# A change to a kernel

A Trainium2 kernel in raw Bass. Each change is traced through the code before it is run; then its result is given, and at the end why.

## The kernel

This version passes the check below. Parts that the changes do not touch are left out, as marked.

~~~python
from contextlib import ExitStack
import numpy as np
import concourse.bass as bass
from concourse import mybir
ALU = mybir.AluOpType
ACT = mybir.ActivationFunctionType
AX_X = mybir.AxisListType.X
F32 = mybir.dt.float32
F32R = mybir.dt.float32r
P = 128
MASKED = -1e30
class Shapes:
# ... lines 13 to 45 left out
def xattn_ffn_kernel(nc, x, ctx_1024, Wk, Wv, bv, Wq, bq, Wo, bo,
# ... lines 47 to 49 left out
    D = sh.d
    NT, KT, TAIL, NKEYS = sh.tiles, sh.ktiles, sh.tail, sh.keys
    DEPTH = wqkv.shape[0]
    INNER = wqkv.shape[2] // 3
    HD = q_scale.shape[1]
    H = INNER // HD
    HID = sh.hid
    WIN = HD
# ... lines 58 to 60 left out
    PAIRS = NT // 2
    HALVES = 2
    UNITS = PAIRS * HALVES
    HK = KT // HALVES
# ... lines 65 to 70 left out
    G = 2
    NG = (HK + G) // G
# ... lines 73 to 85 left out
    def merges_at(u):
        if u == UNITS - 1:
            return PAIRS - 1
        return u // HALVES - 1 if u and u % HALVES == 0 else None
# ... lines 90 to 95 left out
    for u in range(UNITS):
        for g in range(NG):
            if g in exp_late:
                exps.append((u, *exp_late[g]))
            if g in exp_steps and u + 1 < UNITS:
                exps.append((u + 1, *exp_steps[g]))
    exp_at = {e: i for i, e in enumerate(exps)}
    RING = 4
    N_UNITS = DEPTH * NT
    GT = 4
    NG_F = NT // GT
# ... lines 107 to 112 stand in the diff
        def sb(name, shape, dt=F32, stack=ctx):
            return stack.enter_context(nc.sbuf_tensor(name, shape, dt))
        psum = ctx.enter_context(nc.psum_tensor("psum", [P, 8, 512], F32))
        x_sb = sb("x_sb", [P, NT, D])
        y_sb = [sb(f"y{l}", [P, NT, D]) for l in range(DEPTH)]
        mat = sb("mat", [P, 3, P])
        ident, down, edge = mat[:, 0, :], mat[:, 1, :], mat[:, 2, :]
        stats = sb("stats", [P, NT, 6])
        mv = sb("mv", [P, NT, 2])
        rstd = sb("rstd", [P, NT, 1])
        minus_half = sb("minus_half", [P, 2 * H])
        first = ExitStack()
        with first:
            a = lambda name, shape, dt=F32: sb(name, shape, dt, first)
            keyT = a("keyT", [P, 2, NKEYS], F32R)
            qh = a("qh", [P, 2, NT * P], F32R)
            qT = a("qT", [P, NT * P])
            w4 = a("w4", [P, 4, D])
            S0 = a("S0", [P, 2, hkeys[-1]])
            EARLY = 4 * (2 * NKEYS + 3 * NT * P + 4 * D + 2 * hkeys[-1])
# ... lines 133 to 149 left out
            oh = a("oh", [P, HALVES, 2, D])
            mmin = a("mmin", [P, 2])
            al = a("al", [P, HALVES, 2])
# ... lines 153 to 159 left out
        def f(name, shape, dt=F32):
            taken_bytes[0] += 4 * int(np.prod(shape[1:]))
            return sb(name, shape, dt, second)
        wqkv_sb = f("wqkv_sb", [P, DEPTH, 3 * INNER])
        rotl = f("rotl", [P, DEPTH, NT, 2, 2, HD])
        sc_b = f("sc_b", [P, 2, DEPTH, HD])
        mask = f("mask", [P, 2, WIN + P])
        mask_r = f("mask_r", [P, 2, WIN + P], F32R)
# ... lines 168 to 174 stand in the diff
        ra = f("ra", [P, 2, 2, H, HD])
        rb = f("rb", [P, 2, H, HD])
        ss = f("ss", [P, 2 * H])
        rinv = f("rinv", [P, 2, 2 * H])
        r8 = f("r8", [P, 3, H])
        kn = f("kn", [P, H, HD])
        qTh = f("qTh", [P, 2, H // 2, P])
        v_sb = f("v_sb", [P, VS, INNER])
        assert taken_bytes[0] <= EARLY, (taken_bytes[0], EARLY)
        hT = [hT0, f("hT1", [P, WIN + NT * P + 4])]
        wo_sb = f("wo_sb", [P, DEPTH, INNER // P, D])
# ... lines 186 to 192 stand in the diff
        nb = f("nb", [P, 2, H])
        z = f("z", [P, 2, H])
        rz = f("rz", [P, H])
        prob = f("prob", [P, 2, H // 2, WIN + P])
        ptA = f("ptA", [P, 2, H // 2, P])
        ptB = f("ptB", [WIN, 2, H // 2, WIN])
        o_sb = f("o_sb", [P, H, HD])
        oT = f("oT", [P, INNER // P, P])
        y1 = [f(f"yatt{l}", [P, NT, D]) for l in range(DEPTH)]
# ... lines 202 to 209 left out
        gl = f("gl", [P, NBLK, GT * P])
        mid = f("mid", [P, NBLK, GT * P])
        assert taken_bytes[0] <= LATE
        ld_x, ld_w, ld_t, ld_m, ld_b = (sem(s) for s in ("ld_x", "ld_w", "ld_t", "ld_m", "ld_b"))
        LOADS = 5
        ld_c = [sem(f"ld_c{i}") for i in range(LOADS)]
        ld_s, ld_bq = sem("ld_s"), sem("ld_bq")
        stored = sem("stored")
        norm_parts = [slice(0, NT // 2), slice(NT // 2, NT), slice(0, NT - 2), slice(NT - 2, NT)]
        ld_qkv, ld_g, ld_k, ld_wo, ld_f = (sem(s) for s in ("ld_qkv", "ld_g", "ld_k", "ld_wo", "ld_f"))
        half_set = sem("half_set")
        dve_link, act_link, pool_link = sem("dve_link"), sem("act_link"), sem("pool_link")
        var_ready, rstd_ready, xn_ready = sem("var_ready"), sem("rstd_ready"), sem("xn_ready")
        pre_pe, pre_act = sem("pre_pe"), sem("pre_act")
        q_low, bvr_ready, bias_made = sem("q_low"), sem("bvr_ready"), sem("bias_made")
        x_turned, x_moved, q_made, q_high = sem("x_turned"), sem("x_moved"), sem("q_made"), sem("q_high")
        ct_ready, ct_high, ct_low = sem("ct_ready"), sem("ct_high"), sem("ct_low")
        vh_ready, vl_ready = sem("vh_ready"), sem("vl_ready")
        scores_ready, scores_moved = sem("scores_ready"), sem("scores_moved")
        max_ready, prob_ready = sem("max_ready"), sem("prob_ready")
        ring_ready, high_ready, ring_done = sem("ring_ready"), sem("high_ready"), sem("ring_done")
        pv_done, accb_ready, acc_read = sem("pv_done"), sem("accb_ready"), sem("acc_read")
        alpha_in, alpha_ready = sem("alpha_in"), sem("alpha_ready")
# ... lines 233 to 238 stand in the diff
        f_vp = [sem(f"f_vp{i}") for i in range(VS)]
        f_sq, f_ss, f_rinv, f_rab, f_rsum, f_kn, f_r8 = (
            sem(s) for s in ("f_sq", "f_ss", "f_rinv", "f_rab", "f_rsum", "f_kn", "f_r8"))
        f_qT, f_kT, f_qT_moved, f_kT_moved = (sem(s) for s in ("f_qT", "f_kT", "f_qT_moved", "f_kT_moved"))
        a_s, a_nb, a_p, a_t, a_tb, a_tA, a_tB, a_o, a_on, a_oT, a_oTm, a_wo, a_y1 = (
            sem(s) for s in ("a_s", "a_nb", "a_p", "a_t", "a_tb", "a_tA", "a_tB", "a_o", "a_on", "a_oT", "a_oTm",
                             "a_wo", "a_y1"))
        m_left = sem("m_left")
        m_sh, m_h2, m_var, m_rs, m_hn, m_hT, m_h2T, m_w1, m_gelu, m_mid, m_w2, m_y = (
            sem(s) for s in ("m_sh", "m_h2", "m_var", "m_rs", "m_hn", "m_hT", "m_h2T", "m_w1", "m_gelu",
# ... lines 249 to 254 left out
        FFN_LOADS = 2 + DEPTH * (3 * NBLK + 2)
        G_LOADS = 3 * DEPTH
        @block.sync
        def _(sp):
            sp.dma_start(x_sb[:, :, :], x_tok).then_inc(ld_x, 16)
            sp.dma_start(ident, mats[:, 0, :]).then_inc(ld_m, 16)
# ... lines 261 to 263 left out
            def load_weight(i, w):
                sp.dma_start(w4[:, i, :], w).then_inc(ld_w, 16)
# ... lines 266 to 269 left out
            sp.dma_start(bqc[:, :], bq.rearrange("(p a) -> p a", a=1)).then_inc(ld_bq, 16)
            load_weight(2, Wv)
            load_context(1)
            sp.dma_start(bvc[:, :], bv.rearrange("(p a) -> p a", a=1)).then_inc(ld_b, 16)
            sp.dma_start(bob[:, :], bo.rearrange("(a d) -> a d", a=1).broadcast_to([P, D])).then_inc(ld_b, 16)
            for i in range(2, LOADS):
                load_context(i)
            sp.dma_start(rawt[0:TAIL, :], ctx_1024[0, KT * P:NKEYS, :]).then_inc(ld_t, 16)
            sp.dma_start(mat[:, 1:3, :], mats[:, 1:3, :]).then_inc(ld_s, 16)
            sp.wait_ge(scores_ready, UNITS * 2 * CH)
            sp.dma_start(wqkv_sb[:, :, :], wqkv.rearrange("l p n -> p l n")).then_inc(ld_qkv, 16)
            for l in range(DEPTH):
                sp.dma_start(rotl[:, l, :, :, :, :],
                             rot_tab.rearrange("p t (c k d) -> p t c k d", c=2, k=2)).then_inc(ld_g, 16)
                for i, s in enumerate((q_scale, k_scale)):
                    sp.dma_start(sc_b[:, i, l, :], s[l:l + 1, :].broadcast_to([P, HD])).then_inc(ld_g, 16)
            sp.dma_start(mask[:, :, :], mask_tab).then_inc(ld_k, 16)
            sp.wait_ge(pv_done, UNITS * NG)
            sp.dma_start(wo_sb[:, :, :, :], wo.rearrange("l (c p) n -> p l c n", p=P)).then_inc(ld_wo, 16)
# ... lines 289 to 301 stand in the diff
                    sp.wait_ge(a_o, 2 * (n - VS + 2))
                sp.dma_start(v_prev[:, n % VS, :], v_sb[WIN:2 * WIN, n % VS, :]).then_inc(f_vp[n % VS], 16)
            for g in range(NT // GT):
                sp.wait_ge(x_out, g + 1)
                sp.dma_start(out_tok[:, g * GT:(g + 1) * GT, :], x_sb[:, g * GT:(g + 1) * GT, :]).then_inc(stored, 16)
            sp.wait_ge(stored, 16 * (NT // GT))
# ... lines 308 to 311 left out
        def cross_tensor(pe):
# ... lines 313 to 354 left out
            def scores(u, j, c):
# ... lines 356 to 360 left out
                rows = slice((2 * p + j) * P, (2 * p + j + 1) * P)
# ... lines 362 to 382 left out
            def weigh(u, g):
# ... lines 384 to 397 left out
                m.then_inc(pv_done, 1)
# ... lines 399 to 411 left out
            for u in range(UNITS):
                for g in range(NG):
                    turn(u, g)
                    if u and g == 3:
                        output(u - 1)
# ... lines 417 to 432 stand in the diff
                weigh(u, NG - 2)
                weigh(u, NG - 1)
        def last_output(pe):
            pe.wait_ge(acc_read, UNITS)
# ... lines 437 to 439 left out
        def place(n):
            return divmod(n, NT)
        def is_unit(n):
            return 0 <= n < N_UNITS
        def group_from(n, lag):
            m = n - lag
            return m // GT - 1 if m > 0 and m % GT == 0 and m // GT - 1 < DEPTH * NG_F else None
# ... lines 447 to 458 stand in the diff
                front.append(("shift", group_from(n, 0)))
        fat = {e: i for i, e in enumerate(front)}
        taken = {"yT": f_hT, "q": f_q_moved, "k": f_k_moved, "v": f_v_moved, "qT": f_qT_moved, "kT": f_kT_moved,
                 "w2": m_y, "hn": m_h2T, "shift": m_h2}
        def front_bank(kind, n):
            return fat[kind, n] % 2
        def enter_front(pe, kind, n):
            i = fat[kind, n]
            if i >= 2:
                before, m = front[i - 2]
                pe.wait_ge(taken[before], m + 1)
            return psum[:, i % 2, :]
# ... lines 471 to 477 stand in the diff
            pe.transpose(b[:, 0:P], y_sb[l][:, t, :], ident).then_inc(f_yT, 1)
        def project(pe, n):
            l, t = place(n)
            if n == 0:
                pe.wait_ge(ld_qkv, 16)
            pe.wait_ge(f_hT, n + 1)
            h = hT[l][:, WIN + t * P:WIN + (t + 1) * P]
            for i, (kind, made) in enumerate((("q", f_q), ("k", f_k), ("v", f_v))):
                b = enter_front(pe, kind, n)
                pe.matmul(b[:, 0:INNER], h, wqkv_sb[:, l, i * INNER:(i + 1) * INNER], start=True, stop=True)\
                  .then_inc(made, 1)
        def turn_qk(pe, n):
            pe.wait_ge(f_rsum, n + 1)
            b = enter_front(pe, "qT", n)
            for a_ in range(H // 2):
                m = pe.transpose(b[:, a_ * P:(a_ + 1) * P],
                                 ra[:, n % 2, 0, 2 * a_:2 * a_ + 2, :].rearrange("p h d -> p (h d)"), ident)
# ... lines 495 to 503 left out
        def att_scores(pe, n, hg):
# ... lines 505 to 514 left out
            for b in range(2):
                rows = slice(b * HD, (b + 1) * HD)
# ... lines 517 to 535 left out
        def att_weigh(pe, n, hg):
# ... lines 537 to 545 left out
            elif hg == 0:
                pe.wait_ge(accb_ready, UNITS)
            for e in range(H // 2):
# ... lines 549 to 551 left out
                if t:
                    m = pe.matmul(psum[0:WIN, 7, hd * HD:(hd + 1) * HD], ptB[:, hg, e, :],
                                  v_prev[:, (n - 1) % VS, hd * HD:(hd + 1) * HD], start=False, stop=True,
                                  skip_group_check=True)
# ... lines 556 to 576 left out
        def shift(pe, k):
            l, g = divmod(k, NG_F)
            if k == 0:
                pe.wait_ge(ld_f, 16 * FFN_LOADS)
# ... lines 581 to 596 left out
        def hidden(pe, k):
            l = k // NG_F
            pe.wait_ge(m_h2T, k + 1)
            done = min((k + 1) * GT + 2, N_UNITS)
            pe.wait_ge(a_on, done)
            pe.wait_ge(a_y1, min(done, (k + 1) * GT + 1))
            for i, (kind, b) in enumerate(wborder):
                if i >= 2:
                    pe.wait_ge(m_gelu if kind else m_mid, k * NBLK + b)
                c0, w = blk[b]
                pe.matmul(psum[0:w, 6 + i % 2, :], wbsb[:, l, kind * HID + c0:kind * HID + c0 + w],
                          h2T[:, :], start=True, stop=True).then_inc(m_w1, 1)
        def feed_out(pe, k):
            l = k // NG_F
            pe.wait_ge(m_mid, (k + 1) * NBLK)
            bank = enter_front(pe, "w2", k)
# ... lines 613 to 648 stand in the diff
                    out_proj(pe, n - 1)
                if is_unit(n):
                    att_weigh(pe, n, 0)
                    att_weigh(pe, n, 1)
                if group_from(n, 0) is not None:
                    shift(pe, group_from(n, 0))
        @block.scalar
        def _(act):
# ... lines 657 to 666 left out
            def values_high(i):
                if i < LOADS:
                    act.wait_ge(ld_c[i], 16)
                    ts = slice(i * piece, (i + 1) * piece)
                    act.copy(vals[:, 0, ts, :], raw[:, ts, :]).then_inc(vh_ready, 1)
# ... lines 672 to 693 left out
            def high(u, g):
                act.wait_ge(ring_ready, at["T", u, g] + 1)
                k = u * NG + g
                if k >= RING:
                    act.wait_ge(pv_done, k - RING + 1)
                tiles = group(u % HALVES, g)
                rows = tiles[0][1]
# ... lines 701 to 717 left out
            def acc_b(u):
                act.wait_ge(pv_done, (u + 1) * NG)
# ... lines 720 to 722 left out
            def alphas(p):
                act.wait_ge(alpha_in, p + 1)
                act.activation(al[:, :, :], al[:, :, :], ACT.Exp).then_inc(alpha_ready, 1)
            def key_move(n):
                act.wait_ge(f_k, n + 1)
                if n:
                    act.wait_ge(f_rab, n)
                act.copy(qk[:, 1, :, :], psum[:, front_bank("k", n), :].rearrange("p (h d) -> p h d", h=H))\
                   .then_inc(f_k_moved, 1)
            def squares(n):
# ... lines 733 to 736 left out
                act.activation(sq[:, :, :], qk[:, :, :, :].rearrange("p k h d -> p (k h) d"), ACT.Square).then_inc(f_sq, 1)
            def qk_turned(n):
# ... lines 739 to 745 left out
                if n >= NT:
                    act.wait_ge(a_s, 2 * min(n - NT + 2, NT))
# ... lines 748 to 783 left out
            def hn_turned(k):
                l = k // NG_F
                act.wait_ge(m_hT, k + 1)
                if k:
                    act.wait_ge(m_w1, 2 * NBLK * k)
                act.activation(h2T[:, :], psum[:, front_bank("hn", k), :], ACT.Identity, bias=lnc[:, 1, l:l + 1],
                               scale=lnc[:, 0, l:l + 1]).then_inc(m_h2T, 1)
            def gates(k):
                l = k // NG_F
                if k:
                    act.wait_ge(m_mid, k * NBLK)
                for b, (c0, w) in enumerate(blk):
                    act.wait_ge(m_w1, 2 * NBLK * k + 2 * b + 1)
# ... lines 797 to 800 left out
            for u in range(UNITS):
                for g in range(NG):
                    high(u, g)
                    if g in exp_late:
# ... lines 805 to 832 stand in the diff
                    turned_a(n, 0)
                if is_unit(n + 1):
# ... lines 835 to 840 stand in the diff
                    squares(n + 2)
                if group_from(n, 0) is not None:
                    shifted(group_from(n, 0))
        @block.gpsimd
        def _(pool):
# ... lines 846 to 850 left out
            powers(0, norm_parts[0])
            powers(1, norm_parts[1])
            for i in range(LOADS):
                ts = slice(i * piece, (i + 1) * piece)
                pool.wait_ge(vh_ready, i + 1)
                pool.tensor_tensor(vals[:, 1, ts, :], raw[:, ts, :], vals[:, 0, ts, :].bitcast(F32), ALU.subtract)\
# ... lines 857 to 865 left out
            hh = HD // 2
            for l in range(DEPTH):
                for k in range(2):
                    r = rotl[:, l, :, 0, k, :]
                    m = pool.tensor_tensor(r, r, sc_b[:, k, l, :].unsqueeze(1).broadcast_to([P, NT, HD]), ALU.mult)
                    for e in range(2):
                        r = rotl[:, l, :, 1, k, e * hh:(e + 1) * hh]
                        m = pool.tensor_tensor(r, r, sc_b[:, k, l, (1 - e) * hh:(2 - e) * hh].unsqueeze(1)
                                               .broadcast_to([P, NT, hh]), ALU.mult)
                m.then_inc(rot_ready, 1)
            def rotate(n):
                pool.wait_ge(f_rab, n + 1)
                pool.tensor_tensor(ra[:, n % 2, :, :, :], ra[:, n % 2, :, :, :], rb[:, :, :, :], ALU.add).then_inc(f_rsum, 1)
                pool.wait_ge(f_ss, n + 1)
                if n >= 2:
                    pool.wait_ge(f_kn, n - 1)
                pool.tensor_tensor(rinv[:, n % 2, :], ss[:, :], minus_half[:, :], ALU.pow).then_inc(f_rinv, 1)
            def left_half(k):
# ... lines 884 to 887 left out
                pool.tensor_copy(h2[:, :, 0:HD], y1[l][:, g * GT:(g + 1) * GT, 0:HD]).then_inc(m_left, 1)
                pool.wait_ge(m_var, k + 1)
                pool.tensor_tensor(frs[:, :], fve[:, :], minus_half[:, 0:GT], ALU.pow).then_inc(m_rs, 1)
            for n in range(-2, LAST_STEP):
# ... lines 892 to 897 stand in the diff
        @block.vector
        def _(dve):
            links = [0]
            def link(ins):
# ... lines 902 to 920 stand in the diff
            def context_low(i):
                c0, w = 512 * i, min(512, NKEYS - 512 * i)
                dve.wait_ge(ct_high, i + 1)
                dve.tensor_tensor(keyT[:, 1, c0:c0 + w], psum[:, 4 + i % 4, 0:w], keyT[:, 0, c0:c0 + w].bitcast(F32),
                                  ALU.subtract).then_inc(ct_low, 1)
            def query_low(b):
                cols = slice(b * 512, (b + 1) * 512)
                dve.wait_ge(q_high, b + 1)
                dve.scalar_tensor_tensor(qh[:, 1, cols], psum[:, b, :], bqk, qh[:, 0, cols].bitcast(F32),
                                         ALU.add, ALU.subtract).then_inc(q_low, 1)
            dve.wait_ge(ld_x, 16)
            norm_stats(0)
            norm_stats(1)
            dve.wait_ge(ld_b, 32)
            dve.tensor_copy(bvr[:, :], bvc[:, 0:1].broadcast_to([P, P])).then_inc(bvr_ready, 1)
            normalise(0).then_inc(xn_ready, 1)
            context_low(0)
            normalise(1).then_inc(xn_ready, 1)
            dve.wait_ge(pre_act, 2)
            dve.tensor_tensor(bob[:, :], psum[:, 1, D:2 * D], bob[:, :], ALU.add).then_inc(bias_made, 1)
# ... lines 941 to 947 left out
            def move_scores(u, j, c):
# ... lines 949 to 955 left out
                if u >= HALVES:
                    dve.wait_ge(ring_done, at["T", u - HALVES, NG - 1] + 1)
# ... lines 958 to 969 left out
                if c == CH - 1:
                    link(dve.tensor_reduce(nmax[:, u, j:j + 1], cmax[:, u, j, :], AX_X, ALU.max))
                    dve.tensor_scalar(nmax[:, u, j:j + 1], nmax[:, u, j:j + 1], -1.0, None, ALU.mult).then_inc(max_ready, 1)
# ... lines 973 to 987 left out
            def acc_a(u):
# ... lines 989 to 992 left out
                dve.tensor_tensor(uT[:, :], psum[:, 6, 256:512], uT[:, :], ALU.add).then_inc(acc_read, 1)
            def move_output(u):
# ... lines 995 to 1002 left out
                dve.wait_ge(moved, at["O", u, 0] + 1 if u < UNITS - 1 else 1)
            def merge_in(p):
# ... lines 1005 to 1007 left out
                link(dve.tensor_tensor(mmin[:, :], nmax[:, u0, :], nmax[:, u1, :], ALU.min))
                for h, u in ((0, u0), (1, u1)):
                    m = dve.tensor_tensor(al[:, h, :], mmin[:, :], nmax[:, u, :], ALU.subtract)
                m.then_inc(alpha_in, 1)
            def merge_weights(p):
                u0, u1 = HALVES * p, HALVES * p + 1
                dve.wait_ge(alpha_ready, p + 1)
                for h, u in ((0, u0), (1, u1)):
                    dve.wait_ge(prob_ready, exp_at[u, 1, CH - 1] + 1)
                    m = dve.tensor_reduce(zs[:, h, :], zpart[:, u, :, :], AX_X, ALU.add)
                link(m)
                link(dve.tensor_tensor(zs[:, :, :], zs[:, :, :], al[:, :, :], ALU.mult))
                link(dve.tensor_tensor(zt[:, :], zs[:, 0, :], zs[:, 1, :], ALU.add))
                link(dve.reciprocal(zt[:, :], zt[:, :]))
# ... lines 1022 to 1034 stand in the diff
            def h_turn(n):
                l, t = place(n)
                dve.wait_ge(f_yT, n + 1)
                c = WIN + t * P
                dve.tensor_copy(hT[l][0:HD, c:c + P], psum[0:HD, front_bank("yT", n), 0:P])
                dve.tensor_copy(hT[l][HD:D, c + 1:c + 1 + P], psum[HD:D, front_bank("yT", n), 0:P]).then_inc(f_hT, 1)
            def query_move(n):
                dve.wait_ge(f_q, n + 1)
                if n:
                    dve.wait_ge(f_sq, n)
                dve.tensor_copy(qk[:, 0, :, :], psum[:, front_bank("q", n), :].rearrange("p (h d) -> p h d", h=H))\
                   .then_inc(f_q_moved, 1)
            def value_move(n):
                dve.wait_ge(f_v, n + 1)
                if n >= VS:
# ... lines 1050 to 1056 stand in the diff
                dve.wait_ge(f_q_moved, n + 1)
                dve.wait_ge(f_k_moved, n + 1)
                if n:
# ... lines 1060 to 1084 stand in the diff
                dve.tensor_tensor(kn[:, :, :], ra[:, n % 2, 1, :, :],
                                  rinv[:, n % 2, H:2 * H].unsqueeze(2).broadcast_to([P, H, HD]), ALU.mult).then_inc(f_kn, 1)
            def maxima(n, hg):
                i = 2 * n + hg
                dve.wait_ge(a_s, i + 1)
                q = H // 2
                if i >= 4:
                    dve.wait_ge(a_p, i - 3)
                link(dve.tensor_reduce(mx[:, hg * q:(hg + 1) * q].rearrange("p (e b) -> p b e", b=2),
                                       psum[:, 2 + 2 * hg:4 + 2 * hg, 0:2 * (WIN + P)].rearrange("p a (h k) -> p a h k", h=2),
                                       AX_X, ALU.max))
                dve.wait_ge(f_r8, n + 1)
                dve.scalar_tensor_tensor(nb[:, n % 2, hg * q:(hg + 1) * q], mx[:, hg * q:(hg + 1) * q], -1.0,
                                         r8[:, n % 3, hg * q:(hg + 1) * q], ALU.mult, ALU.mult).then_inc(a_nb, 1)
                dve.wait_ge(a_nb, i + 1)
            def turned_b(n, hg):
                l, t = place(n)
                if t:
                    dve.wait_ge(a_tb, moved_b(2 * n + hg))
                    if n >= 2:
                        dve.wait_ge(a_o, 2 * (n - 1) + hg + 1)
                    dve.tensor_copy(ptB[:, hg, :, :], psum[0:WIN, 3 + 2 * hg, 0:H // 2 * WIN].rearrange("p (a t) -> p a t", t=WIN))\
                       .then_inc(a_tB, 1)
            def o_norm(n):
# ... lines 1109 to 1113 left out
                dve.tensor_tensor(o_sb[:, :, :], psum[:, 7, :].rearrange("p (h d) -> p h d", h=H),
                                  rz[:, :].unsqueeze(2).broadcast_to([P, H, HD]), ALU.mult).then_inc(a_on, 1)
                dve.wait_ge(a_on, n + 1)
            def add_att(n):
                l, t = place(n)
                dve.wait_ge(a_wo, n + 1)
                dve.tensor_tensor(y1[l][:, t, :], psum[:, 6, 0:D], y_sb[l][:, t, :], ALU.add).then_inc(a_y1, 1)
            def group_stats(k):
# ... lines 1122 to 1127 left out
                link(m)
                for s in range(GT):
                    m = dve.bn_aggr(fmv[:, s, :], fstats[:, s, :])
                link(m)
                dve.tensor_scalar(fve[:, :], fmv[:, :, 1], EPS, None, ALU.add).then_inc(m_var, 1)
            def group_norm(k):
# ... lines 1134 to 1136 left out
                for s in range(GT):
                    m = dve.tensor_scalar(hn[:, s, :], h2[:, s, :], fmv[:, s, 0:1], frs[:, s:s + 1],
                                          ALU.subtract, ALU.mult)
                m.then_inc(m_hn, 1)
                dve.wait_ge(m_hn, k + 1)
            def gated(k):
# ... lines 1143 to 1148 stand in the diff
                    dve.scalar_tensor_tensor(mid[0:w, b, :], psum[0:w, 7, :],
                                             b1c[0:w, l, 0, b:b + 1], gl[0:w, b, :], ALU.add, ALU.mult).then_inc(m_mid, 1)
            def add_feed(k):
                l, g = divmod(k, NG_F)
                ts = slice(g * GT, (g + 1) * GT)
                fed = psum[:, front_bank("w2", k), :].rearrange("p (s d) -> p s d", d=D)
                dve.wait_ge(m_w2, k + 1)
                if l + 1 < DEPTH:
                    dve.tensor_tensor(y_sb[l + 1][:, ts, :], fed, y1[l][:, ts, :], ALU.add).then_inc(m_y, 1)
                else:
                    dve.tensor_tensor(last[:, :, :], fed, y1[l][:, ts, :], ALU.add).then_inc(m_y, 1)
                    dve.wait_ge(m_y, k + 1)
                    dve.tensor_tensor(x_sb[:, ts, :], x_sb[:, ts, :], last[:, :, :], ALU.add).then_inc(x_out, 1)
                    dve.wait_ge(x_out, g + 1)
# ... lines 1163 to 1166 left out
            for u in range(UNITS):
                for g in range(NG):
                    low(u, g)
                    if u == 0 and g == 9:
                        link(dve.tensor_tensor(x_sb[:, :, :], x_sb[:, :, :],
# ... lines 1172 to 1235 stand in the diff
                if is_unit(n + 2):
                    square_sums(n + 2)
                if is_unit(n):
# ... lines 1239 to 1245 stand in the diff
                    normalise(3).then_inc(y0_ready, 1)
                if group_from(n, 0) is not None:
                    group_stats(group_from(n, 0))
_INS = ['x', 'ctx_1024', 'L0_xattn_Wk', 'L0_xattn_Wv', 'L0_xattn_bv', 'L0_xattn_Wq', 'L0_xattn_bq', 'L0_xattn_Wo',
        'L0_xattn_bo', 'L0_ffn_wqkv', 'L0_ffn_q_scale', 'L0_ffn_k_scale', 'L0_ffn_wo', 'L0_ffn_ln_g', 'L0_ffn_ln_b',
        'L0_ffn_w1', 'L0_ffn_b1', 'L0_ffn_w2', 'L0_ffn_b2']
_OUTS = [((1, 1024, 128), 'float32')]
def kernel(**inputs):
# ... lines 1254 to 1262 left out
    for name, a in given.items():
        arrays[f"in_{name}_dram"] = a
        args.append(nc.dram_tensor(f"in_{name}_dram", a.shape, _mybir.dt.from_np(a.dtype), kind="ExternalInput").ap())
    for i, (shape, dtype) in enumerate(_OUTS):
        dt = _mybir.dt.from_np(_np.dtype(dtype))
        args.append(nc.dram_tensor(f"out_{i}_dram", shape, dt, kind="ExternalOutput").ap())
# ... lines 1269 to 1272 left out
~~~

## The check

Each version is built for the chip and then run in the instruction-level simulator with its race detector on. The run must end, and the outputs must be finite and agree with the reference within bounds. A version can fail by a data race, a semaphore race, a deadlock, NaN or inf, wrong values, a read of memory that it has not written, or a refusal by the build. The simulator fills memory that was never written with NaN and refuses most reads of bytes that still belong to an earlier tile. The race detector takes semaphore waits and drains, with what follows from them, as order. Queue order serves between TensorE's matmuls and transposes, except in the row-tile case below; on another engine it does not order a compute instruction's write after an earlier compute instruction's read, whatever the distance. It also counts as data races, when nothing orders them, two engines on one PSUM bank and 32-partition quadrant, reads included; two matmuls from different row tiles of one tiling mode into one bank and quadrant; and two Pool instructions in which different Q7 cores both read or both write the same 16 partitions, the cores being counted from each operand's start partition. A wait on an engine's compute instruction covers its earlier compute instructions. Most reads of SBUF or PSUM bytes last written under another tensor's name are refused, padding included.

## Change 1, to the kernel above

~~~diff
--- before.py
+++ after.py
@@ -107,6 +107,9 @@
     NBLK = (HID + P - 1) // P
     VS = 4
     blk = [(b * P, min(P, HID - b * P)) for b in range(NBLK)]
+    HID_PAD = blk[-1][1] // 32 * 32
+    B2_ROW = -(-blk[-1][1] // 32) * 32
+    assert B2_ROW < P
     with ExitStack() as ctx:
         def sem(name):
             return ctx.enter_context(nc.semaphore(name))
@@ -168,7 +171,6 @@
         ident_r = f("ident_r", [P, P], F32R)
         assert taken_bytes[0] <= 4 * 2 * NKEYS
         kTh = f("kTh", [P, H // 2, WIN + NT * P])
-        ones_row = f("ones_row", [1, P])
         hT0 = f("hT0", [P, WIN + NT * P + 4])
         qk = f("qk", [P, 2, H, HD])
         sq = f("sq", [P, 2 * H, HD])
@@ -186,7 +188,6 @@
         wbsb = f("wbsb", [P, DEPTH, 2 * HID])
         w2_sb = f("w2_sb", [P, DEPTH, NBLK, D])
         b1c = f("b1c", [P, DEPTH, 2, NBLK])
-        b2r = f("b2r", [1, DEPTH, D])
         lnc = f("lnc", [P, 2, DEPTH])
         v_prev = f("v_prev", [WIN, VS, INNER])
         mx = f("mx", [P, H])
@@ -233,6 +234,7 @@
         last_made, last_read = sem("last_made"), sem("last_read")
         y0_ready = sem("y0_ready")
         x_out = sem("x_out")
+        pads_set = sem("pads_set")
         rot_ready, ends_set, const_ready = sem("rot_ready"), sem("ends_set"), sem("const_ready")
         f_yT, f_hT, f_q, f_k, f_v, f_q_moved, f_k_moved, f_v_moved = (
             sem(s) for s in ("f_yT", "f_hT", "f_q", "f_k", "f_v", "f_q_moved", "f_k_moved", "f_v_moved"))
@@ -289,13 +291,15 @@
             sp.dma_start(wbsb[:, :, :], w1.rearrange("l p n -> p l n")).then_inc(ld_f, 16)
             for l in range(DEPTH):
                 for b, (c0, w) in enumerate(blk):
+                    if b == NBLK - 1:
+                        sp.wait_ge(pads_set, 2)
                     sp.dma_start(w2_sb[0:w, l, b, :], w2[l, c0:c0 + w, :]).then_inc(ld_f, 16)
                     for k in range(2):
                         sp.dma_start(b1c[0:w, l, k, b:b + 1],
                                      b1[l, k * HID + c0:k * HID + c0 + w].rearrange("(p a) -> p a", a=1)).then_inc(ld_f, 16)
                 sp.dma_start(lnc[:, 0, l:l + 1], ln_g[l, :].rearrange("(p a) -> p a", a=1)).then_inc(ld_f, 16)
                 sp.dma_start(lnc[:, 1, l:l + 1], ln_b[l, :].rearrange("(p a) -> p a", a=1)).then_inc(ld_f, 16)
-            sp.dma_start(b2r[:, :, :], b2.rearrange("(a l) d -> a l d", a=1)).then_inc(ld_f, 16)
+            sp.dma_start(w2_sb[B2_ROW:B2_ROW + 1, :, NBLK - 1, :], b2.rearrange("(a l) d -> a l d", a=1)).then_inc(ld_f, 16)
             for n in range(N_UNITS):
                 sp.wait_ge(f_v_moved, n + 1)
                 if n >= VS:
@@ -417,16 +421,16 @@
                     if g in SC_STEP and u + 1 < UNITS:
                         scores(u + 1, *divmod(SC_STEP[g], CH))
                     if u == UNITS - 1:
-                        if g == 3:
+                        if g == 1:
                             pe.wait_ge(scores_moved, UNITS * 2 * CH)
                             turn_y(pe, 0)
-                        if g == 4:
+                        if g == 3:
                             project(pe, 0)
-                        if g == 7:
+                        if g == 6:
                             turn_y(pe, 1)
                         if g == 8:
                             project(pe, 1)
-                        if g == 10:
+                        if g == 11:
                             turn_qk(pe, 0)
                     if g >= 2:
                         weigh(u, g - 2)
@@ -447,12 +451,17 @@
         LAST_STEP = N_UNITS + 3
         front = []
         for n in range(-2, LAST_STEP):
-            if group_from(n, 2) is not None:
+            feed = group_from(n, 2) is not None
+            if feed:
                 front.append(("w2", group_from(n, 2)))
             if is_unit(n + 2):
-                front += [(kind, n + 2) for kind in ("yT", "q", "k", "v")]
+                front.append(("yT", n + 2))
+            if is_unit(n + 2) and not feed:
+                front += [(kind, n + 2) for kind in ("q", "k", "v")]
             if is_unit(n + 1):
                 front += [(kind, n + 1) for kind in ("qT", "kT")]
+            if is_unit(n + 2) and feed:
+                front += [(kind, n + 2) for kind in ("q", "k", "v")]
             if group_from(n, 1) is not None:
                 front.append(("hn", group_from(n, 1)))
             if group_from(n, 0) is not None:
@@ -471,7 +480,7 @@
         def turn_y(pe, n):
             l, t = place(n)
             if l == 0:
-                pe.wait_ge(y0_ready, 1 if t < NT - 2 else 2)
+                pe.wait_ge(y0_ready, t // 2 + 1)
             else:
                 pe.wait_ge(m_y, (l - 1) * NG_F + t // GT + 1)
             b = enter_front(pe, "yT", n)
@@ -613,36 +622,40 @@
             for s in range(GT):
                 o = bank[:, s * D:(s + 1) * D]
                 for b, (c0, w) in enumerate(blk):
-                    pe.matmul(o, mid[0:w, b, s * P:(s + 1) * P], w2_sb[0:w, l, b, :], start=(b == 0), stop=False,
-                              skip_group_check=True)
-                m = pe.matmul(o, ones_row[:, :], b2r[:, l, :], start=False, stop=True, skip_group_check=True)
+                    rows = w if b < NBLK - 1 else B2_ROW + 1
+                    m = pe.matmul(o, mid[0:rows, b, s * P:(s + 1) * P], w2_sb[0:rows, l, b, :], start=(b == 0),
+                                  stop=(b == NBLK - 1), skip_group_check=True)
             m.then_inc(m_w2, 1)
         @block.tensor
         def _(pe):
             cross_tensor(pe)
             for n in range(0, LAST_STEP):
-                if group_from(n, 2) is not None:
-                    hidden(pe, group_from(n, 2))
+                feed = group_from(n, 2) is not None
                 if is_unit(n):
                     att_scores(pe, n, 0)
-                if group_from(n, 2) is not None:
-                    feed_out(pe, group_from(n, 2))
-                if is_unit(n + 2):
+                if is_unit(n + 2) and not feed:
                     turn_y(pe, n + 2)
                 if is_unit(n):
                     att_scores(pe, n, 1)
+                if feed:
+                    hidden(pe, group_from(n, 2))
+                    feed_out(pe, group_from(n, 2))
                 if n == 0:
                     last_output(pe)
                 if is_unit(n - 1):
                     turn_o(pe, n - 1)
-                if is_unit(n + 2):
+                if is_unit(n + 2) and not feed:
                     project(pe, n + 2)
                 if is_unit(n):
                     att_turn(pe, n, 0)
+                if is_unit(n + 2) and feed:
+                    turn_y(pe, n + 2)
                 if is_unit(n + 1):
                     turn_qk(pe, n + 1)
                 if is_unit(n):
                     att_turn(pe, n, 1)
+                if is_unit(n + 2) and feed:
+                    project(pe, n + 2)
                 if group_from(n, 1) is not None:
                     turn_hn(pe, group_from(n, 1))
                 if is_unit(n - 1):
@@ -805,28 +818,29 @@
                         expo(u, *exp_late[g])
                     if g in exp_steps and u + 1 < UNITS:
                         expo(u + 1, *exp_steps[g])
-                    if g == 7 and merges_at(u) is not None:
+                    if g == 4 and merges_at(u) is not None:
                         alphas(merges_at(u))
                     if u == UNITS - 1:
+                        if g == 3:
+                            key_move(0)
                         if g == 4:
-                            key_move(0)
-                        if g == 5:
                             squares(0)
                         if g == 8:
                             key_move(1)
                         if g == 9:
                             squares(1)
-                        if g == 11:
+                        if g == 12:
                             qk_turned(0)
                 acc_b(u)
             for n in range(0, LAST_STEP):
-                if group_from(n, 2) is not None:
+                feed = group_from(n, 2) is not None
+                if feed:
                     gates(group_from(n, 2))
                 if is_unit(n):
                     probs(n, 0)
                 if is_unit(n - 1):
                     o_turned(n - 1)
-                if is_unit(n + 2):
+                if is_unit(n + 2) and not feed:
                     key_move(n + 2)
                 if is_unit(n):
                     probs(n, 1)
@@ -835,6 +849,8 @@
                     qk_turned(n + 1)
                 if is_unit(n):
                     turned_a(n, 1)
+                if is_unit(n + 2) and feed:
+                    key_move(n + 2)
                 if group_from(n, 1) is not None:
                     hn_turned(group_from(n, 1))
                 if is_unit(n + 2):
@@ -892,6 +908,11 @@
                 if is_unit(n + 2):
                     rotate(n + 2)
                 if n == 0:
+                    pool.wait_ge(pv_done, UNITS * NG)
+                    pool.memset(w2_sb[HID_PAD:P, :, NBLK - 1, :], 0.0).then_inc(pads_set, 1)
+                    pool.memset(mid[HID_PAD:P, NBLK - 1, :], 0.0).then_inc(pads_set, 1)
+                    pool.wait_ge(pads_set, 2)
+                    pool.memset(mid[B2_ROW:B2_ROW + 1, NBLK - 1, :], 1.0).then_inc(pads_set, 1)
                     powers(3, norm_parts[3])
                 if group_from(n, 0) is not None:
                     left_half(group_from(n, 0))
@@ -902,19 +923,22 @@
                 links[0] += 1
                 ins.then_inc(dve_link, 1)
                 dve.wait_ge(dve_link, links[0])
-            def norm_stats(i):
-                ts = range(NT)[norm_parts[i]]
+            def channel_sums(ts):
                 for t in ts:
                     m = dve.bn_stats(stats[:, t, :], x_sb[:, t, :])
-                link(m)
+                return m
+            def norm_stats(i, sums=True):
+                ts = range(NT)[norm_parts[i]]
+                if sums:
+                    link(channel_sums(ts))
                 for t in ts:
                     m = dve.bn_aggr(mv[:, t, :], stats[:, t, :])
                 link(m)
                 dve.tensor_scalar(rstd[:, norm_parts[i], :], mv[:, norm_parts[i], 1:2], EPS, None, ALU.add)\
                    .then_inc(var_ready, 1)
-            def normalise(i):
+            def normalise(i, ts=None):
                 dve.wait_ge(rstd_ready, i + 1)
-                for t in range(NT)[norm_parts[i]]:
+                for t in range(NT)[norm_parts[i]] if ts is None else ts:
                     m = dve.tensor_scalar(y_sb[0][:, t, :], x_sb[:, t, :], mv[:, t, 0:1], rstd[:, t, 0:1],
                                           ALU.subtract, ALU.mult)
                 return m
@@ -1022,13 +1046,9 @@
                 for j in range(2):
                     m = dve.tensor_scalar(al[:, :, j], al[:, :, j], zt[:, j:j + 1], None, ALU.mult)
                 link(m)
-            def merge(p):
+            def merge(p, h):
                 for j in range(2):
-                    m = dve.scalar_tensor_tensor(x_sb[:, 2 * p + j, :], oh[:, 0, j, :], al[:, 0, j:j + 1],
-                                                 x_sb[:, 2 * p + j, :], ALU.mult, ALU.add)
-                link(m)
-                for j in range(2):
-                    m = dve.scalar_tensor_tensor(x_sb[:, 2 * p + j, :], oh[:, 1, j, :], al[:, 1, j:j + 1],
+                    m = dve.scalar_tensor_tensor(x_sb[:, 2 * p + j, :], oh[:, h, j, :], al[:, h, j:j + 1],
                                                  x_sb[:, 2 * p + j, :], ALU.mult, ALU.add)
                 link(m)
             hh = HD // 2
@@ -1050,7 +1070,7 @@
                     dve.wait_ge(a_o, 2 * (n - VS + 1))
                     dve.wait_ge(f_vp[n % VS], 16 * (n // VS))
                 dve.tensor_copy(v_sb[:, n % VS, :], psum[:, front_bank("v", n), :]).then_inc(f_v_moved, 1)
-            def rotate(n):
+            def rotate(n, k):
                 l, t = place(n)
                 if t == 0:
                     dve.wait_ge(rot_ready, l + 1)
@@ -1060,25 +1080,27 @@
                     dve.wait_ge(f_rsum, n)
                 if n >= 2:
                     dve.wait_ge(f_qT, n - 1)
-                for k in range(2):
-                    dve.tensor_tensor(ra[:, n % 2, k, :, :], qk[:, k, :, :],
-                                      rotl[:, l, t, 0, k, :].unsqueeze(1).broadcast_to([P, H, HD]), ALU.mult)
-                    for e in range(2):
-                        m = dve.tensor_tensor(rb[:, k, :, e * hh:(e + 1) * hh], qk[:, k, :, (1 - e) * hh:(2 - e) * hh],
-                                              rotl[:, l, t, 1, k, e * hh:(e + 1) * hh].unsqueeze(1).broadcast_to([P, H, hh]),
-                                              ALU.mult)
-                m.then_inc(f_rab, 1)
+                dve.tensor_tensor(ra[:, n % 2, k, :, :], qk[:, k, :, :],
+                                  rotl[:, l, t, 0, k, :].unsqueeze(1).broadcast_to([P, H, HD]), ALU.mult)
+                for e in range(2):
+                    m = dve.tensor_tensor(rb[:, k, :, e * hh:(e + 1) * hh], qk[:, k, :, (1 - e) * hh:(2 - e) * hh],
+                                          rotl[:, l, t, 1, k, e * hh:(e + 1) * hh].unsqueeze(1).broadcast_to([P, H, hh]),
+                                          ALU.mult)
+                if k == 1:
+                    m.then_inc(f_rab, 1)
             def square_sums(n):
                 dve.wait_ge(f_sq, n + 1)
                 if n:
                     dve.wait_ge(f_rinv, n)
                 link(dve.tensor_reduce(ss[:, :], sq[:, :, :], AX_X, ALU.add))
                 dve.tensor_scalar(ss[:, :], ss[:, :], 1e-24, None, ALU.max).then_inc(f_ss, 1)
-            def key_norm(n):
+            def query_factor(n):
                 dve.wait_ge(f_rinv, n + 1)
                 if n >= 3:
                     dve.wait_ge(a_p, 2 * (n - 2))
                 dve.tensor_scalar(r8[:, n % 3, :], rinv[:, n % 2, 0:H], QK_SCALE, None, ALU.mult).then_inc(f_r8, 1)
+            def key_norm(n):
+                dve.wait_ge(f_rinv, n + 1)
                 dve.wait_ge(f_rsum, n + 1)
                 if n:
                     dve.wait_ge(f_kT, n)
@@ -1143,6 +1165,8 @@
                 l = k // NG_F
                 if k:
                     dve.wait_ge(m_w2, k)
+                else:
+                    dve.wait_ge(pads_set, 3)
                 for b, (c0, w) in enumerate(blk):
                     dve.wait_ge(m_gelu, k * NBLK + b + 1)
                     dve.wait_ge(m_w1, 2 * NBLK * k + 2 * b + 2)
@@ -1172,64 +1196,87 @@
                                                bob[:, :].unsqueeze(1).broadcast_to([P, NT, D]), ALU.add))
                     if u and g == 3:
                         move_output(u - 1)
-                    if merges_at(u) is not None:
-                        if g == 6:
+                        if merges_at(u) is not None:
                             merge_in(merges_at(u))
-                        if g == 8:
+                    if merges_at(u) is not None and u < UNITS - 1:
+                        if g == 5:
                             merge_weights(merges_at(u))
-                            if u < UNITS - 1:
-                                merge(merges_at(u))
+                        if g in (6, 7):
+                            merge(merges_at(u), g - 6)
                     if g in SC_STEP and u + 1 < UNITS:
                         move_scores(u + 1, *divmod(SC_STEP[g], CH))
-                    if u == UNITS - 2 and g == 10:
-                        norm_stats(2)
+                    if u == UNITS - 2:
+                        if 8 <= g < 8 + PAIRS - 1:
+                            channel_sums((2 * (g - 8), 2 * (g - 8) + 1))
+                        if g == 8 + PAIRS - 1:
+                            norm_stats(2, sums=False)
                     if u == UNITS - 1:
+                        if g < PAIRS - 1:
+                            normalise(2, (2 * g, 2 * g + 1)).then_inc(y0_ready, 1)
                         if g == 0:
-                            normalise(2).then_inc(y0_ready, 1)
-                            link(dve.memset(ones_row[:, :], 1.0))
-                            link(dve.memset(hT[0][:, 0:WIN + 1], 0.0))
+                            dve.memset(hT[0][:, 0:WIN + 1], 0.0)
+                        if g == 1:
                             dve.memset(kTh[:, :, 0:WIN], 0.0).then_inc(ends_set, 1)
+                        if g == 2:
+                            h_turn(0)
                         if g == 3:
-                            h_turn(0)
+                            query_move(0)
                         if g == 4:
-                            query_move(0)
                             value_move(0)
                         if g == 5:
-                            rotate(0)
-                            square_sums(0)
+                            rotate(0, 0)
+                        if g == 6:
+                            rotate(0, 1)
                         if g == 7:
                             h_turn(1)
+                            square_sums(0)
                         if g == 8:
                             query_move(1)
+                            merge_weights(PAIRS - 1)
+                        if g == 9:
                             value_move(1)
-                        if g == 9:
+                        if g == 10:
+                            query_factor(0)
                             key_norm(0)
-                            rotate(1)
+                        if g == 11:
+                            rotate(1, 0)
+                        if g == 12:
+                            rotate(1, 1)
                             square_sums(1)
                 acc_a(u)
             for n in range(0, LAST_STEP):
-                if group_from(n, 2) is not None:
-                    gated(group_from(n, 2))
+                feed = group_from(n, 2) is not None
                 if is_unit(n):
                     maxima(n, 0)
-                if group_from(n, 2) is not None:
-                    add_feed(group_from(n, 2))
-                if is_unit(n + 2):
+                if is_unit(n + 2) and not feed:
                     h_turn(n + 2)
                 if is_unit(n):
                     maxima(n, 1)
+                if feed:
+                    gated(group_from(n, 2))
+                    add_feed(group_from(n, 2))
+                if is_unit(n + 2) and not feed:
+                    query_move(n + 2)
                 if is_unit(n + 1):
+                    query_factor(n + 1)
                     key_norm(n + 1)
-                if is_unit(n + 2):
-                    query_move(n + 2)
+                if is_unit(n + 2) and not feed:
                     value_move(n + 2)
+                if is_unit(n + 2) and feed:
+                    h_turn(n + 2)
                 if is_unit(n):
                     turned_b(n, 0)
                 if group_from(n, 1) is not None:
                     group_norm(group_from(n, 1))
+                if is_unit(n + 2) and feed:
+                    query_move(n + 2)
+                    value_move(n + 2)
+                if is_unit(n) and feed:
+                    turned_b(n, 1)
                 if is_unit(n + 2):
-                    rotate(n + 2)
-                if is_unit(n):
+                    rotate(n + 2, 0)
+                    rotate(n + 2, 1)
+                if is_unit(n) and not feed:
                     turned_b(n, 1)
                 if is_unit(n - 1):
                     add_att(n - 1)
@@ -1239,7 +1286,8 @@
                     o_norm(n)
                 if n == 0:
                     move_output(UNITS - 1)
-                    merge(PAIRS - 1)
+                    merge(PAIRS - 1, 0)
+                    merge(PAIRS - 1, 1)
                     norm_stats(3)
                     dve.memset(hT[1][:, 0:WIN + 1], 0.0)
                 if n == 1:
~~~

### Trace

1. Hunks in the diff's order.
- `HID_PAD`, `B2_ROW`: new constants from the last hidden block.
- `ones_row`, `b2r` removed: later `f(...)` tensors move down.
- `pads_set`: new semaphore.
- SP: `wait_ge(pads_set, 2)` before each last-block w2 load; b2 goes into `w2_sb[B2_ROW:B2_ROW+1, :, NBLK-1, :]`.
- PE last unit: `turn_y`, `project`, `turn_qk` at g = 1, 3, 6, 8, 11.
- `front`: new order on feed steps, banks 0 and 1.
- `turn_y`: waits `y0_ready >= t // 2 + 1`.
- `feed_out`: the ones matmul folds into the last block.
- PE main loop: feed after both score halves; `turn_y`, `project` later.
- ACT: `alphas` at g 4, last-unit steps shifted, `key_move` later on feed steps.
- Pool: three memsets at n = 0.
- DVE: `channel_sums`, split `normalise`, `merge`, `rotate`; `query_factor` split off; loop reordered.

2. Sizes. `hT` is cut at HD, and D is the whole partition count in `hT[l][HD:D...]` and `h2T`. Bank 7 viewed as (h d) fills 512 columns. `front` groups units by GT = 4. PAIRS is NT // 2; the numbers below use NT = 8, so PAIRS = 4, UNITS = 8, NG_F = 2. HID and the key count are left out.

3. Bias row. For a last block of w rows, zeros cover HID_PAD..127 of `w2_sb` and `mid`. DMA then fills 0..w-1 and row B2_ROW, and `gated` fills `mid[0:w]`. Rows w..B2_ROW-1 stay zero on both sides, and the ones row is never overwritten because B2_ROW >= w. `rows = B2_ROW + 1` reads only these. Each output slice therefore receives b2 exactly once, in the last matmul with `stop=True`. With one bank and NBLK matmuls per slice, only the first has `start`, as before. All starts are multiples of 32. Whether HID_PAD is 32 cannot be settled from the printed lines.

4. Writers before readers. Pool writes the two zero regions, waits `pads_set` 2, then writes ones. That wait also separates different Q7 cores writing the partition group at B2_ROW. SP waits for 2, which covers the w2 memset, so the later b2 load is ordered too. DVE waits for 3 in `gated(0)`, and PE reaches `mid` through `m_mid`. All increments come from Pool's own memsets, so no wait has two possible sources. `FFN_LOADS` still counts w1, three loads per block, two lnc loads and one b2 load.

5. Could the memsets land on first-phase tensors still in use? `pool.wait_ge(pv_done, UNITS * NG)` is the same gate as the `wo_sb` load, and `assert taken_bytes[0] <= LATE` still holds with less space. What lies under `mid` is left out. `oh` and `al`, read later, are declared in another part of the first stack.

6. Does SP stall the unit loop? SP waits for Pool at n = 0, after Pool's `rotate(2)`, which needs `f_rab` 3 from DVE step 0. DVE step 0 needs PE `project(2)`. `v_prev` is first needed by `att_weigh` at n = 1, so PE step 0 does not depend on what SP issues behind this wait. No cycle.

7. `front` against PE order. Prelude: yT0 q0 k0 v0 yT1 q1 k1 v1 qT0 kT0, matching g = 1, 3, 6, 8, 11. Feed step n = 6: w2, yT8, qT7, kT7, q8, k8, v8. PE issues `feed_out`, `turn_y(8)`, `turn_qk(7)`, `project(8)`: the same order. Step 5 has hn and step 4 has shift at their old places. At the tail, n = 18 gives w2 with no unit, which is consistent.

8. Prelude waits. v0 waits `f_q_moved` 1, given by DVE at g 3. yT1 waits `f_k_moved` 1, from ACT at g 3. q1 waits v0 moved (DVE g 4), k1 waits `f_hT` 2 (DVE g 7), v1 waits q1 moved (DVE g 8). qT0 waits k1 moved (ACT g 8, needing `f_rab` 1 from g 6), and kT0 waits v1 moved (DVE g 9) with `f_kn` 1 at g 10. `output(u - 1)` precedes `project(0)` at PE g 3, so DVE's `move_output` at g 3 is served. `alphas` at ACT g 4 follows `merge_in` at DVE g 3. ACT and DVE use g == 12, so NG must be at least 13; the key count is left out. No cycle follows.

9. Feed step 6. PE does both score halves, then `hidden(0)`, needing `a_on` 6 and `a_y1` 5, both from step 5. ACT starts with `gates(0)`; DVE finishes both `maxima` before `gated(0)`. `add_feed(0)` gives `m_y` 1, which `turn_y(8)` needs. kT7 waits `f_hT` 9, and DVE's `h_turn(8)` stands before `turned_b(6, 0)`. q8 and k8 wait for qT7 and kT7, moved by ACT's `qk_turned(7)` before its `key_move(8)`. DVE has `query_move` and `value_move` in the order that v8 needs. `turned_b(6, 1)` comes before the rotates. This closes.

10. `y0_ready`. Increments at g = 0, 1, 2 give 1, 2, 3; `normalise(3)` gives 4. Tiles 0 to 7 wait for 1, 1, 2, 2, 3, 3, 4, 4. Correct.

11. Writes after reads on DVE. `query_move(1)` at g 8 overwrites `qk[:, 0]`, read by `rotate(0, 0)` at g 5. The wait on `f_sq` does not cover DVE, but `square_sums(0)` at g 7 contains `link(dve.tensor_reduce(ss...))`, whose self-wait covers both rotates. `rotate(1, 1)` at g 12 is likewise followed by `square_sums(1)`. `merge(p, h)` ends in `link(m)`, so `channel_sums` from g 8 reads settled tiles 0..5.

12. Two links went from instructions that stay. Is `bn_aggr` at g 11 ordered after `bn_stats` at g 8..10? `norm_stats(2, sums=False)` skips the link. Between them stand `low(u, 11)` and perhaps `move_scores`, whose last chunk links; `SC_STEP` is left out. At least one engine instruction lies between if `low` issues on DVE.

13. Is the `hT[0][:, 0:WIN + 1]` memset at g 0 ordered before `h_turn(0)` at g 2? Column 64 of partitions 0..63 is written twice. `f_yT` 1 hangs on `y0_ready` 1, incremented before the memset, so it does not cover it. Between the two lie the `normalise` calls of g 1 and g 2, the `kTh` memset and `low`. `project(0)` reads after `f_hT`, which covers both writes. This is a write after a write several instructions later, not a write after a read. The Trainium skill's Vector page has the next op start when the pipe empties, and says one intervening op removed the stale read of adjacent instructions, but warns that the drain itself is no visibility fence. Whether the detector accepts distance for this kind is open; the values come out right.

14. Weighing. Arithmetic, bank order and waits close. The riskiest new accesses are the unlinked `hT` memset and the unlinked `bn_stats`; a data race there is the leading alternative. The stated rule refuses queue order to writes after reads, and every such pair traced has its self-wait: `link(dve.tensor_reduce(ss...))` closes the tightest. The forecast is a narrow pass.

Verdict before the run: it passes the check (chance of passing: 56 in 100).

### Result

The version failed with a data race.

~~~text
RaceCondition: Single-core race (core 0)
READ(stats) without proper synchronization with prior op WRITE(stats) which is DVE instruction #302, but this READ is only synchronized with DVE instructions through #301.
Prior Instruction I-5594 : DVE BNStats out=[dt.float32@stats_set+12:[[48, 128], [1, 6]]] in=[dt.float32@x_sb_set+256:[[1024, 128], [1, 128]]] 
Current Instruction I-5604 : DVE BNStatsAggregate out=[dt.float32@mv_set+4:[[16, 128], [1, 2]]] in=[dt.float32@stats_set+12:[[48, 128], [1, 6]]] 
~~~

## Trying a fix

Step 12 found it: `stats_set+12` is tile 2, written at g 9 as #302; I-5604 aggregates it into `mv_set+4`, covered only through #301. Linking `channel_sums` restores the lost self-wait. Step 13's `hT[0]` memset lost its link likewise, so it regains one.

~~~diff
--- before.py
+++ after.py
@@ -1208,5 +1208,5 @@
                     if u == UNITS - 2:
                         if 8 <= g < 8 + PAIRS - 1:
-                            channel_sums((2 * (g - 8), 2 * (g - 8) + 1))
+                            link(channel_sums((2 * (g - 8), 2 * (g - 8) + 1)))
                         if g == 8 + PAIRS - 1:
                             norm_stats(2, sums=False)
@@ -1215,5 +1215,5 @@
                             normalise(2, (2 * g, 2 * g + 1)).then_inc(y0_ready, 1)
                         if g == 0:
-                            dve.memset(hT[0][:, 0:WIN + 1], 0.0)
+                            link(dve.memset(hT[0][:, 0:WIN + 1], 0.0))
                         if g == 1:
                             dve.memset(kTh[:, :, 0:WIN], 0.0).then_inc(ends_set, 1)
~~~

Each group of `bn_stats` is now waited for before `norm_stats(2, sums=False)` reads `stats`, and the memset finishes before `h_turn(0)` rewrites column 64. `link` counts its own increments and waits only on DVE, so no cycle and no space is added. What remains is a fault that the first race hid: the memsets over `mid` reuse bytes whose earlier owners are left out, and the reordered feed steps have not yet run. A pass is likelier than not. Chance of passing: 82 in 100.

The patched version failed with a data race.

~~~text
RaceCondition: Serialization hazard (Pool instruction with Q7 core 4 writing SBUF partitions 64-79 then Pool instruction with Q7 core 0 writing SBUF partitions 64-79): the earlier instruction is Pool instruction #35 and engine Pool is only synchronized with Pool instructions through #33 when the current instruction issues; two Q7 cores both reading, or both writing, the same 16 SBUF partitions at the same time can corrupt data and hang the Pool engine (seen on trn2 hardware). Make the Pool engine wait for the earlier instruction's completion before it issues the current one.
Earlier instruction:
I-4814 :  PL TensorTensor wait:S[f_kn]>=1 out=[dt.float32@rinv_set:[[32, 128], [1, 16]]] in=[dt.float32@ss_set:[[16, 128], [1, 16]], dt.float32@minus_half_set:[[16, 128], [1, 16]]] op=AluOpType.pow  update:S[f_rinv]++1
Current instruction:
[cut]
~~~

### A second try, on top of the first

The race on `stats` is gone; a fault it hid now shows. Pool #35, I-4814, is the `pow` into `rinv` of `rotate(2)`, as `f_kn` 1 shows. It starts at partition 0, so core 4 writes 64-79. The current instruction is cut; core 0 writing there needs a start at 64: likely the new `w2_sb[HID_PAD:P]` memset, next in code order, with `HID_PAD` 64. `pv_done` orders no `rotate(2)` result, hence only #33. Pool must wait for its own third `f_rinv`. The same slip lies behind the memsets: the ones memset at `B2_ROW` is likely followed by the `pow` of `powers(3, norm_parts[3])` over partitions from 0, and nothing printed waits for it, so `pads_set` 3 is awaited there.

~~~diff
--- before.py
+++ after.py
@@ -909,4 +909,5 @@
                     rotate(n + 2)
                 if n == 0:
+                    pool.wait_ge(f_rinv, n + 3)
                     pool.wait_ge(pv_done, UNITS * NG)
                     pool.memset(w2_sb[HID_PAD:P, :, NBLK - 1, :], 0.0).then_inc(pads_set, 1)
@@ -914,4 +915,5 @@
                     pool.wait_ge(pads_set, 2)
                     pool.memset(mid[B2_ROW:B2_ROW + 1, NBLK - 1, :], 1.0).then_inc(pads_set, 1)
+                    pool.wait_ge(pads_set, 3)
                     powers(3, norm_parts[3])
                 if group_from(n, 0) is not None:
~~~

By n = 0 Pool has issued `rotate(0)`, `rotate(1)` and `rotate(2)`, so `f_rinv` reaches 3 and the wait covers #35 and all before it. The two zero memsets share a start and hence their cores; the ones memset is fenced on both sides. Both waits are on Pool's own earlier instructions, so no cycle arises. The risk left is what lies under `mid` in the first phase, and the reordered feed steps beyond this point. Chance of passing: 82 in 100.

The patched version passed the check.

The pass bears out both causes: the links give the order that the check asks for, and the `f_rinv` wait separates the Q7 cores. Linking once at g 10 would have covered all `stats` writes; the links at g 8 and g 9 are more than the order needs. The `hT[0]` link and the `pads_set` 3 wait, which guesses at `powers`, were not tested alone. "Pool must wait for its own third `f_rinv`": any wait ordered after it serves. The message cuts the current instruction and the value of `HID` is left out, so the memset at `HID_PAD` is inferred from the start at partition 64 and the code order. The hidden fault lay in the Q7 cores, not in the bytes under `mid` or the feed steps that the first try named. Nothing ran on a chip.

## Why change 1 failed

The check counts waits and drains as order between Vector instructions, not distance. Before the change, `link(m)` inside `norm_stats` stood between the writes and the aggregates. The patch cures that fault for the check.

The Vector page warns that the drain does not make a same-engine read after write safe, but measured that one intervening op removes the stale read. Five other `bn_stats` or `bn_aggr` instructions separate every write here from its read, so a chip is likely unharmed, though that measurement used other instructions.

The second fault has another rule: two Q7 cores may not both read, or both write, the same 16 partitions unless a wait or an explicit drain separates the two Pool instructions. Cores count from the operand's start partition, so changing the start changes the owner. This hazard is real on trn2; the paragraph on the chip below speaks of the race on `stats` alone. Before the change no padding memset with its own start stood behind `rotate`.

On a chip. Only the checker objects to this; by the code and the pages no harm to the result on a chip follows (not run).

The trace in hindsight. Step 12 found the exact pair and asked the right question, then left it open with "At least one engine instruction lies between if `low` issues on DVE". Distance is no order for this check. The printed contrast was a warning: `norm_stats` with sums still uses `link(channel_sums(ts))`, while the new call has neither `link` nor an increment. A wait in the left-out lines of `low` or `move_scores` could still have covered the writes; the message shows that none covered #302.

Step 14 then narrowed the rule to writes after reads and forecast a pass on those.

Step 13 left the unlinked `hT[0]` memset open in the same way. The patched version links it; no run shows whether it would have been reported.

Step 4 compared the Pool memsets only with one another. Step 6 even placed them after Pool's `rotate(2)`, yet the cores of that neighbour were not compared, and the second run failed there. The neighbour on the other side, `powers(3, norm_parts[3])`, now has a wait before it, but no run shows that it was needed.

To carry over. When a change splits a linked Vector producer from its consumer across loop steps, find the wait that covers the last write before each read; instructions lying between them are not an order for this checker. When it adds a Pool instruction with a new start partition, compare its Q7 cores with those of every Pool instruction, before or after it, that no wait or explicit drain separates from it, on the partitions that both read or both write.
